# A change to a kernel

A Trainium2 kernel in raw Bass. Each change is traced through the code before it is run; then its result is given, and at the end why.

## The inputs

From the reference program:

~~~python
kernel_name = 'mk_macaron_d2_jaxref_r8_f95d7f'
~~~

The reference program's inputs, by name, type and shape:

~~~text
L0_attn_x: float32 [32, 256, 128]
L0_attn_Wq: float32 [128, 128]
L0_attn_bq: float32 [128]
L0_attn_Wd: float32 [128, 32]
L0_attn_bd: float32 [32]
L0_attn_Wu: float32 [32, 256]
L0_attn_bu: float32 [256]
L0_attn_Wo: float32 [128, 128]
L0_attn_bo: float32 [128]
L0_ffn_weight: float32 [128, 128]
L0_ffn_aux_weight1: float32 [128, 128]
L0_ffn_aux_weight2: float32 [128, 128]
L0_ffn_bias: float32 [128]
L1_attn_Q: float32 [64, 128, 16]
L1_attn_K: float32 [64, 128, 16]
L1_attn_V: float32 [64, 128, 16]
L1_attn_W: float32 [128, 64, 16]
L1_ffn_w_freq_real: float32 [128, 128]
L1_ffn_w_freq_imag: float32 [128, 128]
L1_ffn_bias: float32 [128]
~~~

## The kernel

This version passes the check below. Parts that the changes do not touch are left out, as marked.

~~~python
import concourse.bass as bass
import numpy as np
from concourse import mybir
from contextlib import ExitStack
F32 = mybir.dt.float32
F32R = mybir.dt.float32r
BF16 = mybir.dt.bfloat16
ALU = mybir.AluOpType
ACT = mybir.ActivationFunctionType
AX = mybir.AxisListType
B, T, D = 32, 256, 128
P = 128
TILES = B * T // P
BT = T // P
G = 16
GT = TILES // G
GB = B // G
GW = GT * D
H0, R = 16, 32
E0 = D // H0
H, DQ, DV = 16, 64, 64
PAIRS = H // 2
EPS = 1e-5
# ... lines 24 to 30 stand in the diff
        self.i, self.step, self.base = i, step, base
    def __add__(self, n):
        return Count(self.i, self.step, self.base + n)
    __radd__ = __add__
    def __sub__(self, n):
        return self + -n
    def __mul__(self, n):
        return Count(self.i, self.step * n, self.base * n)
    __rmul__ = __mul__
def count(n):
    return n.i * n.step + n.base if isinstance(n, Count) else n
def phases(eng, plan, early={}):
    def turn(stages, t):
        for lead, f in stages:
            if 0 <= t + lead < G:
                f(t + lead, (t + lead) % 2)
    last = (G - LEAD) // 2
    before = []
    for k, stages in enumerate(plan):
        for t in range(-LEAD, 2):
            if t < 0:
                turn(before, G + t)
            if (k, t) in early:
                early[k, t]()
            turn(stages, t)
        with eng.Fori(1, last) as i:
            for j in range(2):
                for lead, f in stages:
                    f(Count(i, 2, j + lead), (j + lead) % 2)
        for t in range(2 * last, G - LEAD):
            if (k, t) in early:
                early[k, t]()
            turn(stages, t)
        before = stages
    for t in range(G - LEAD, G):
        if (k, t) in early:
            early[k, t]()
        turn(before, t)
# ... lines 69 to 76 left out
def has_batch(b):
    return isinstance(b, Count) or b < B
def above_0(n):
    return isinstance(n, Count) or n > 0
def build(nc, x, Wq, bq, Wd, bd, Wu, bu, Wo, bo, W1, W2, W3, ffn_bias, Q, K, V, W, w_re, w_im, fft_bias, dft, out):
    ctx = ExitStack()
    with ctx:
        def sb(name, shape, dt=F32):
            return ctx.enter_context(nc.sbuf_tensor(name, shape, dt))
        def sem(name):
            return ctx.enter_context(nc.semaphore(name))
# ... lines 88 to 90 left out
        ones_bf = sb("ones_bf", [P, 512], BF16)
        head_mask = sb("head_mask", [P, GB, P])
        wq_s = sb("wq_s", [P, D]); wdT_s = sb("wdT_s", [R, D]); wu_s = sb("wu_s", [R, 2 * D])
        bd_s = sb("bd_s", [R, 1]); wo_s = sb("wo_s", [P, D])
# ... lines 95 to 114 stand in the diff
        act_pause = sb("act_pause", [P, 2])
        pause = sb("pause", [P, 7])
        z_bst = sb("z_bst", [P, BT, 6]); z_mv = sb("z_mv", [P, BT, 2]); z_veps = sb("z_veps", [P, BT])
        z_rstd = sb("z_rstd", [P, BT]); z_xn = sb("z_xn", [P, BT * D]); z_xT = sb("z_xT", [P, T])
        xn = sb("xn", [P, 2, GW])
        xT = sb("xT", [P, 2, GW])
        th = sb("th", [P, 2, GW])
        xl_hi = sb("xl_hi", [P, 2, GW], F32R); xl_lo = sb("xl_lo", [P, 2, GW], F32R)
        eq = sb("eq", [P, GW]); rq = sb("rq", [P, GW]); ek = sb("ek", [P, GT, P])
        phq = sb("phq", [P, 2, GW]); phk = sb("phk", [P, GT, P])
        vones = sb("vones", [P, GT, P + 1])
        cbd = sb("cbd", [P, GB, P + H0])
        den = sb("den", [P, GT, H0]); zr = sb("zr", [P, GT, H0])
        y0 = sb("y0", [P, GT, P]); yT0 = sb("yT0", [P, GW])
# ... lines 129 to 134 left out
        vv = space[:, 0:2 * BT * H * DV].rearrange("p (r t n) -> p r t n", r=2, t=BT)
        y_ring = space[:, 2 * BT * H * DV:]
        yT = y_ring.rearrange("p (r a t) -> p r a t", r=2, a=PAIRS)
        ps = ctx.enter_context(nc.psum_tensor("ps", [P, 8, 512], F32))
        in_x = [sem(f"in_x{k}") for k in range(3)]; in_ffn = sem("in_ffn")
        in_small = sem("in_small"); in_bias = sem("in_bias"); in_qk = sem("in_qk"); in_v = sem("in_v"); in_w = sem("in_w")
        pool_const = sem("pool_const");
        su_pe = sem("su_pe"); su_ev = sem("su_ev"); su_row = sem("su_row"); bias_ready = sem("bias_ready")
# ... lines 143 to 149 stand in the diff
        ctx_done = sem("ctx_done"); cbd_ready = sem("cbd_ready"); nd_done = sem("nd_done")
        den_ready = sem("den_ready"); zr_ready = sem("zr_ready"); y0_ready = sem("y0_ready"); y0t_done = sem("y0t_done"); yT0_ready = sem("yT0_ready")
        qk_done = sem("qk_done"); qk_out = sem("qk_out"); qkhi_ready = sem("qkhi_ready"); qklo_ready = sem("qklo_ready")
        s_done = sem("s_done"); max_ready = sem("max_ready"); exp_ready = sem("exp_ready")
        rinv_ready = sem("rinv_ready"); pn_ready = sem("pn_ready"); pt_done = sem("pt_done")
        pTa_ready = sem("pTa_ready"); pTb_ready = sem("pTb_ready")
        pv_done = sem("pv_done"); y_ready = sem("y_ready")
        v_done = sem("v_done"); v_ready = sem("v_ready"); w_done = sem("w_done")
        xhi_ready = sem("xhi_ready"); xlo_ready = sem("xlo_ready")
        z_stats_done = sem("z_stats_done"); z_mv_ready = sem("z_mv_ready"); z_veps_ready = sem("z_veps_ready")
        z_rstd_ready = sem("z_rstd_ready"); z_xn_ready = sem("z_xn_ready"); z_tr_done = sem("z_tr_done")
        z_xT_ready = sem("z_xT_ready"); out_ready = sem("out_ready"); out_done = sem("out_done")
# ... lines 162 to 164 left out
        def xg(g, t=0, n=GT):
            return x_all[:, bass.ds(count(g * GW + t * D), n * D)]
        def xb(b, t=0, n=BT):
            return x_all[:, bass.ds(count(b * (BT * D) + t * D), n * D)]
        LIN_Q, LIN_KV, LIN_C, LIN_N, LIN_O = 1, 2, 4, 5, 7
        kv = ps[:, LIN_KV:LIN_KV + 2, :].rearrange("p b (t n) -> p (b t) n", n=2 * P)
        num_den = ps[:, LIN_N:LIN_N + 2, :].rearrange("p b (t n) -> p (b t) n", n=2 * P)
        BANK_OUT = 5
        def y_turned(g):
            return LIN_O if isinstance(g, int) and g == G - 1 else 0
        BANK_QK, BANK_S, BANK_X, BANK_T, BANK_Y = 0, 1, 5, 6, 7
        FIRST_X_BANK, FIRST_V_BANKS = BANK_Y, (BANK_X, BANK_T)
        FFN1, LIN, FFN2, SPEC1 = range(4)
        SOFT = 4 * G
# ... lines 179 to 185 left out
        def _(sp):
# ... lines 187 to 190 left out
            for loaded, g0, g1 in zip(in_x, X_LOADS, X_LOADS[1:]):
                if g0 == X_LOADS[2]:
                    for dst, src in ((bd_s[:], bd.unsqueeze(1)), (wdT_s[:], Wd), (wu_s[:], Wu), (wq_s[:], Wq), (wo_s[:], Wo),
# ... lines 194 to 196 left out
            sp.dma_start(qk_weights[:, 0:H * DQ], Q).then_inc(in_qk, 16)
            sp.dma_start(qk_weights[:, H * DQ:], K).then_inc(in_qk, 16)
            sp.dma_start(v_weights, V).then_inc(in_v, 16)
            sp.dma_start(out_weights, W).then_inc(in_w, 16)
            with sp.Fori(0, G) as i:
                g = Count(i)
                sp.wait_ge(out_ready, count(GB * g + GB))
                sp.dma_start(out[bass.ds(count(g * GB), GB)].rearrange("b (t p) d -> p (b t) d", p=P),
                             xg(g).rearrange("p (t d) -> p t d", d=D)).then_inc(out_done, 16)
            sp.wait_ge(out_done, 16 * G)
        @block.gpsimd
        def _(pool):
            nc.gpsimd.memset(ident[:], 0.0).then_inc(pool_step, 1)
            nc.gpsimd.memset(mask[:], 0.0).then_inc(pool_step, 1)
# ... lines 211 to 216 stand in the diff
            pool.wait_ge(pool_step, 3)
            nc.gpsimd.affine_select(out=ident[:], in_=ident[:], compare_op=ALU.not_equal, fill=1.0, base=0,
                                    pattern=[[-1, P]], channel_multiplier=1).then_inc(pool_const, 1)
            nc.gpsimd.affine_select(out=mask[:], in_=mask[:], compare_op=ALU.is_ge, fill=MASKED, base=P,
                                    pattern=[[-1, T]], channel_multiplier=1).then_inc(pool_const, 1)
            hm = head_mask[:].rearrange("p a (h e) -> p (a h) e", e=E0)
            nc.gpsimd.affine_select(out=hm, in_=hm, compare_op=ALU.is_ge, fill=0.0, base=0,
                                    pattern=[[0, GB], [-E0, H0], [0, E0]], channel_multiplier=1).then_inc(pool_step, 1)
            pool.wait_ge(pool_step, 4)
# ... lines 226 to 232 stand in the diff
                if w == GT and above_0(n - 1):
# ... lines 234 to 249 stand in the diff
                nc.gpsimd.tensor_tensor(pr[:, buf, :, 0, :], pr[:, buf, :, 0, :],
                                        r[:, :, 0:1].to_broadcast([P, 2, P]), ALU.mult)
                nc.gpsimd.tensor_tensor(pr[:, buf, :, 1:3, :].rearrange("p h b k -> p h (b k)"),
                                        pr[:, buf, :, 1:3, :].rearrange("p h b k -> p h (b k)"),
                                        r[:, :, 1:2].to_broadcast([P, 2, 2 * P]), ALU.mult).then_inc(pn_ready, 1)
            def z_inv_std(b):
# ... lines 256 to 271 stand in the diff
            z_inv_std(B - 1)
        @block.vector
        def _(dve):
            nc.vector.memset(bias_bf[:], 0.0)
            nc.vector.memset(kvrow[:], 0.0)
            steps = [0]
            def rowstep(ins):
                steps[0] += 1
                ins.then_inc(su_row, 1)
                dve.wait_ge(su_row, count(steps[0]))
            def split(cur, at, n):
                for part in range(3):
                    piece = bias_bf[32 * part:32 * part + 1, at:at + n]
                    rowstep(nc.vector.tensor_copy(piece, cur))
                    if part < 2:
                        nxt = rest[:, part, 0:n]
                        rowstep(nc.vector.tensor_copy(nxt, piece))
                        rowstep(nc.vector.tensor_tensor(nxt, cur, nxt, ALU.subtract))
# ... lines 290 to 297 stand in the diff
                nc.vector.tensor_tensor(wkv_lo[:], ps[:, 4, 0:2 * D], wkv_hi[:].bitcast(F32), ALU.subtract)
                nc.vector.tensor_tensor(wq_lo[:], wq_s[:], wq_hi[:].bitcast(F32), ALU.subtract).then_inc(wlin_ready, 1)
                dve.wait_ge(su_pe, 4)
                bu_kv = rows[0:1, KV_B:KV_B + 2 * D].rearrange("p (h s e) -> p s h e", s=2, e=E0)
                for s in range(2):
                    rowstep(nc.vector.tensor_tensor(kvrow[:, s * D:(s + 1) * D].rearrange("p (h e) -> p h e", e=E0),
                                                    ps[0:1, 7, s * D:(s + 1) * D].rearrange("p (h e) -> p h e", e=E0),
                                                    bu_kv[:, s], ALU.add))
                rowstep(nc.vector.tensor_scalar(kvrow[:, 0:D], kvrow[:, 0:D], 1.0, None, ALU.add))
                split(kvrow[:], KV_B, 2 * D)
                nc.vector.memset(rest[:, 0, 0:1], 0.0).then_inc(bias_ready, 1)
            def stats(n, xs, w, j, x_at):
                if above_0(x_at):
                    dve.wait_ge(x_ready, count(x_at))
# ... lines 312 to 316 left out
                for t in range(w):
                    last = nc.vector.bn_aggr(mv[:, j, t, :], bst[:, j, t, :])
                last.then_inc(mv_ready, 1)
            def normalise(n, xs, w, j):
                dve.wait_ge(rstd_ready, count(n + 1))
                if above_0(n - 1):
                    dve.wait_ge(tr_done, count(n - 1))
                for t in range(w):
                    last = nc.vector.tensor_scalar(xn[:, j, t * D:(t + 1) * D], xs(t), mv[:, j, t, 0:1],
                                                   rstd[:, j, t:t + 1], ALU.subtract, ALU.mult)
                last.then_inc(xn_ready, 1)
            def g_stats(phase):
                def f(g, j):
                    if phase == FFN1 and isinstance(g, int) and g in X_LOADS:
                        dve.wait_ge(in_x[X_LOADS.index(g)], 16)
                    stats(g + phase * G, lambda t: xg(g, t, 1), GT, j, 0 if phase == FFN1 else g + ((phase - 1) * G + 1))
                return f
            def g_norm(phase):
                return lambda g, j: normalise(g + phase * G, lambda t: xg(g, t, 1), GT - ACT_TILES[phase], j)
# ... lines 336 to 343 stand in the diff
                    dve.wait_ge(done, count(g + (base + 1)))
                    nc.vector.tensor_tensor(xg(g), ps[:, bank(j), :], xg(g), ALU.add).then_inc(x_ready, 1)
                return f
# ... lines 347 to 352 left out
            def phi_q(g, j):
# ... lines 354 to 356 left out
                nc.vector.scalar_tensor_tensor(out=phq[:, j, :], in0=eq[:], scalar=1.0, in1=rq[:],
                                               op0=ALU.min, op1=ALU.add).then_inc(phq_ready, 1)
            def x_lin_low(g, j):
                dve.wait_ge(xT_ready, count(g + (G + 1)))
                if isinstance(g, Count) or g >= 2:
# ... lines 362 to 364 left out
            def context_mask(g, j):
# ... lines 366 to 368 left out
                c = ps[:, LIN_C, :].rearrange("p (b n) -> p b n", b=GB)
                nc.vector.tensor_tensor(cbd[:, :, 0:P], c[:, :, 0:P], head_mask[:], ALU.mult)
                nc.vector.tensor_tensor(cbd[:, :, P:], head_mask[:].rearrange("p b (h e) -> p b h e", e=E0)[:, :, :, 0],
# ... lines 372 to 378 stand in the diff
                if above_0(g):
                    dve.wait_ge(y0t_done, count(g))
                nc.vector.tensor_tensor(y0[:].rearrange("p t (h e) -> p t h e", e=E0),
                                        num_den[:, :, 0:P].rearrange("p t (h e) -> p t h e", e=E0),
                                        zr[:].unsqueeze(3).to_broadcast([P, GT, H0, E0]), ALU.mult).then_inc(y0_ready, 1)
            def ln_soft_stats(b, j):
                stats(b + SOFT, lambda t: xb(b, t, 1), BT, j, 4 * G if above_0(b - 1) else 3 * G + 1)
            def ln_soft_norm(b, j):
                normalise(b + SOFT, lambda t: xb(b, t, 1), BT, j)
            def x_low(b, j, bank=BANK_X):
# ... lines 389 to 421 left out
            def values_copy(b, j, c):
# ... lines 423 to 426 left out
                nc.vector.tensor_copy(vv[:, j, c % 2, 512 * (c // 2):512 * (c // 2) + 512], ps[:, BANK_X, :]).then_inc(v_ready, 1)
            def add_z(b, w_after=None):
                dve.wait_ge(w_done, count(b + 1 if w_after is None else w_after))
# ... lines 430 to 436 stand in the diff
                for t in range(BT):
                    last = nc.vector.bn_stats(z_bst[:, t, :], xb(b, t, 1))
                last.then_inc(z_stats_done, 1)
                dve.wait_ge(z_stats_done, count(b + 1))
                nc.vector.memset(pause[:, 5:6], 0.0)
                for t in range(BT):
                    last = nc.vector.bn_aggr(z_mv[:, t, :], z_bst[:, t, :])
                last.then_inc(z_mv_ready, 1)
            def z_norm(b, t):
# ... lines 446 to 449 left out
                nc.vector.tensor_scalar(z_xn[:, t * D:(t + 1) * D], xb(b, t, 1), z_mv[:, t, 0:1],
                                        z_rstd[:, t:t + 1], ALU.subtract, ALU.mult).then_inc(z_xn_ready, 1)
            def qk_weights_low(s):
                dve.wait_ge(su_hi, 2 * s + 2)
                at = slice(s * H * DQ, (s + 1) * H * DQ)
                nc.vector.scalar_tensor_tensor(out=wqk_lo[:, s, :], in0=qk_weights[:, at], scalar=QK_SCALES[s],
                                               in1=wqk_hi[:, s, :].bitcast(F32), op0=ALU.mult, op1=ALU.subtract).then_inc(su_lo, 1)
# ... lines 457 to 459 left out
            def first_norm():
                ln_soft_norm(0, 0)
                ln_soft_stats(1, 1)
# ... lines 463 to 470 stand in the diff
            x_low(0, 0, FIRST_X_BANK)
            qk_low(0, 0)
            qk_low(1, 1)
            mask_scores(0, 0)
            mask_scores(1, 1)
            def batch(b, jb, first=False, last=False):
                for p in range(0, PAIRS, 2):
# ... lines 478 to 481 left out
                    if p == LN_TURN and has_batch(b + 2):
                        ln_soft_stats(b + 2, jb)
                    if p == Z_TURN and not first:
                        z_stats(b - 1)
                    if p == X_TURN and not last:
                        x_low(b + 1, 1 - jb)
                    if p == 0:
                        values_copy(b, jb, 2)
                    if p == V_TURN and not last:
                        values_copy(b + 1, 1 - jb, 0)
# ... lines 492 to 521 left out
        def _(act):
            for done, dst, src in ((in_bias, rows[:, FFN_B:FFN_B + D], ffn_bias.unsqueeze(0)), (in_small, bq_col[:], bq.unsqueeze(1)),
                                   (in_bias, rows[:, FFT_B:FFT_B + D], fft_bias.unsqueeze(0)),
                                   (in_bias, rows[:, BO_B:BO_B + D], bo.unsqueeze(0)), (in_bias, rows[:, KV_B:KV_B + 2 * D], bu.unsqueeze(0))):
                act.dma_start(dst, src).then_inc(done, 16)
            act.wait_ge(su_pe, 1)
            nc.scalar.copy(w23[:], ps[:, 2, 0:D]).then_inc(su_ev, 1)
            act.wait_ge(su_pe, 2)
            nc.scalar.copy(wc[:], ps[:, 3, 0:D]).then_inc(su_ev, 1)
            def small_out():
                act.wait_ge(su_pe, 3)
                nc.scalar.copy(abT[:, 0, :], ps[:, 3, 0:D])
                nc.scalar.mul(abT[:, 1, :], ps[:, 3, D:2 * D], -1.0).then_inc(su_ev, 1)
# ... lines 535 to 541 stand in the diff
                    at = slice(512 * i, 512 * i + 512)
                    nc.scalar.mul(wqk_hi[:, s, at], qk_weights[:, 1024 * s + 512 * i:1024 * s + 512 * i + 512], QK_SCALES[s]).then_inc(su_hi, 1)
            def v_weights_high():
                act.wait_ge(in_v, 16)
                for i in range(2):
                    at = slice(512 * i, 512 * i + 512)
                    nc.scalar.copy(v_hi[:, at], v_weights[:, at]).then_inc(su_hi, 1)
            def w_out():
                act.wait_ge(in_w, 16)
                for i in range(2):
                    nc.scalar.mul(wz[:, 4 * i:4 * i + 4, :].rearrange("p h d -> p (h d)"), out_weights[:, 512 * i:512 * i + 512],
                                  OUT_SCALE).then_inc(su_ev, 1)
            def act_norm(phase):
                def f(g, j):
                    n = g + phase * G
                    act.wait_ge(shift_ready, count(n + 1))
                    if above_0(n - 1):
                        act.wait_ge(tr_done, count(n - 1))
                    nc.scalar.copy(act_pause[:, j:j + 1], shift[:, j, 0:1])
                    for t in range(GT - ACT_TILES[phase], GT):
                        last = nc.scalar.activation(xn[:, j, t * D:(t + 1) * D], xg(g, t, 1), ACT.Identity,
                                                    bias=shift[:, j, t:t + 1], scale=rstd[:, j, t:t + 1])
                    last.then_inc(xn_act_ready, 1)
                return f
            def xT_out(phase):
                def f(g, j):
                    act.wait_ge(tr_done, count(g + (phase * G + 1)))
                    if phase == LIN and (isinstance(g, Count) or g >= 2):
                        act.wait_ge(q_done, count(g - 1))
                        act.wait_ge(kv_done, count(g - 1))
                    else:
                        if above_0(g + (phase * G - 1)):
                            act.wait_ge(mm_done, count(g + (phase * G - 1)))
                    if phase == LIN:
                        nc.scalar.copy(xl_hi[:, j, :], ps[:, 0, :]).then_inc(xT_ready, 1)
                    else:
                        nc.scalar.copy(xT[:, j, :], ps[:, j, :]).then_inc(xT_ready, 1)
                return f
            def tanh(phase, k):
                def f(g, j):
                    act.wait_ge(mm_done, count(g + (phase * G + 1)))
                    if above_0(g + (phase * G - 1)):
# ... lines 584 to 589 stand in the diff
                    act.wait_ge(phk_ready, count(g))
                nc.scalar.activation(ek[:], kv[:, :, 0:P], ACT.Exp, bias=-1.0).then_inc(ek_ready, 1)
            def values_lin(g, j):
                if above_0(g):
                    act.wait_ge(ctx_done, count(g))
                nc.scalar.copy(vones[:, :, 0:P], kv[:, :, P:2 * P]).then_inc(v0_ready, 1)
# ... lines 596 to 601 left out
            def y0T_out(g, j):
                act.wait_ge(y0t_done, count(g + 1))
                act.wait_ge(mm_done, count(g + G))
                nc.scalar.copy(yT0[:], ps[:, y_turned(g), :]).then_inc(yT0_ready, 1)
# ... lines 606 to 612 stand in the diff
                act.wait_ge(tr_done, count(b + (SOFT + 1)))
                if above_0(2 * PAIRS * (b - 1)):
                    act.wait_ge(s_done, count(2 * PAIRS * (b - 1)))
                nc.scalar.copy(x_hi[:, j, :], ps[:, bank, 0:T]).then_inc(xhi_ready, 1)
            def qk_whole(n):
# ... lines 618 to 621 left out
                nc.scalar.copy(qk_raw[:], ps[:, BANK_QK, :]).then_inc(qk_out, 1)
            def qk_high_even(n, evens):
# ... lines 624 to 626 left out
                nc.scalar.copy(qk_hi[:, 0], qk_raw[:, P:]).then_inc(qkhi_ready, 1)
            def qk_high_odd(n):
# ... lines 629 to 631 left out
                nc.scalar.copy(qk_odd[:], ps[:, BANK_QK, :].rearrange("p (s k) -> p s k", s=2)[:, :, 0:P])
                nc.scalar.copy(qk_hi[:, 1], ps[:, BANK_QK, P:]).then_inc(qkhi_ready, 1)
# ... lines 634 to 648 left out
            def probs_T(n, j):
# ... lines 650 to 652 left out
                nc.scalar.copy(pT[:, j].rearrange("p h b q -> p (h b q)")[:, 512:768], ps[:, BANK_Y, j * T:(j + 1) * T]).then_inc(pTb_ready, 1)
            def values_out(b, j, c, bank=BANK_X):
# ... lines 655 to 658 left out
                nc.scalar.copy(vv[:, j, c % 2, 512 * (c // 2):512 * (c // 2) + 512], ps[:, bank, :]).then_inc(v_ready, 1)
            def y_out(b, jb, p, first=False):
# ... lines 661 to 664 left out
                if at > 0:
                    nc.scalar.copy(y_ring[:, (at - 1) * T:(at + 1) * T], ps[:, BANK_Y, :]).then_inc(y_ready, 1)
                else:
                    if not first:
                        nc.scalar.copy(yT[:, 1, PAIRS - 1, :], ps[:, BANK_Y, 0:T])
                    nc.scalar.copy(yT[:, 0, 0, :], ps[:, BANK_Y, T:2 * T]).then_inc(y_ready, 1)
            def last_y_out():
                act.wait_ge(pv_done, B * PAIRS)
                nc.scalar.copy(yT[:, 1, PAIRS - 1, :], ps[:, BANK_Y, 0:T]).then_inc(y_ready, 1)
            def z_xT_out(b, w_after=None):
# ... lines 675 to 677 left out
                nc.scalar.copy(z_xT[:], ps[:, BANK_X, T:2 * T]).then_inc(z_xT_ready, 1)
# ... lines 679 to 722 left out
        def _(pe):
            mm, tr = nc.tensor.matmul, nc.tensor.transpose
# ... lines 725 to 727 left out
            mm(ps[:, 2, 0:D], w123_s[:, 1, :], w123_s[:, 2, :], start=True, stop=True).then_inc(su_pe, 1)
            pe.wait_ge(su_ev, 1)
            mm(ps[:, 3, 0:D], w123_s[:, 0, :], w23[:], start=True, stop=True).then_inc(su_pe, 1)
            pe.wait_ge(su_ev, 2)
            def small_products():
# ... lines 733 to 737 left out
                mm(ps[:, 3, D:2 * D], wre_s[:], nsin, start=False, stop=True, skip_group_check=True).then_inc(su_pe, 1)
                pe.wait_ge(su_ev, 3)
# ... lines 740 to 744 left out
                mm(ps[:, 2, D:2 * D], abT[:, 1, :], sin, start=False, stop=True, skip_group_check=True).then_inc(su_pe, 1)
            def transpose(phase):
                def f(g, j):
                    n = g + phase * G
                    pe.wait_ge(xn_ready, count(g + (phase * G + 1)))
                    pe.wait_ge(xn_act_ready, count(n + 1))
                    if phase == LIN and above_0(g):
                        pe.wait_ge(xllo_ready, count(g))
                        if above_0(g - 2):
                            pe.wait_ge(yT0_ready, count(g - 2))
                    elif phase == FFN2 and isinstance(g, int) and g == 0:
                        pe.wait_ge(xllo_ready, G)
                        pe.wait_ge(yT0_ready, G - 1)
                    elif phase == LIN or isinstance(g, int) and g == 0:
                        if above_0(n):
                            pe.wait_ge(xT_ready, count(n))
                    elif above_0(n - 1):
                        pe.wait_ge(xT_ready, count(n - 1))
                    if phase == FFN2 and isinstance(g, int) and g == 1:
                        pe.wait_ge(eq_ready, G)
                    for t in range(GT):
                        last = tr(ps[:, 0 if phase == LIN else j, t * P:(t + 1) * P], xn[:, j, t * D:(t + 1) * D], ident[:])
                    last.then_inc(tr_done, 1)
                return f
            def bias_rows(at, n):
                return bias_bf[:, at:at + n].unsqueeze(1).to_broadcast([P, 512 // n, n])
            def product(phase, w, bias, freed, before):
                def f(g, j):
                    pe.wait_ge(xT_ready, count(g + (phase * G + 1)))
                    if phase == FFN1 and isinstance(g, int) and g == 0:
                        pe.wait_ge(bias_ready, 1)
                    if phase == FFN2 and isinstance(g, int) and g == 0:
                        pe.wait_ge(y0_ready, G)
                    if above_0(g + (before - 1)):
                        pe.wait_ge(freed, count(g + (before - 1)))
                    bank = ps[:, BANK_OUT + j, :]
                    mm(bank.rearrange("p (t d) -> p t d", d=D), ones_bf[:, 0:P], bias_rows(bias, D), start=True, stop=False,
                       skip_group_check=True)
                    for t in range(GT):
                        last = mm(bank[:, t * D:(t + 1) * D], xT[:, j, t * P:(t + 1) * P], w, start=False, stop=True,
                                  skip_group_check=True)
                    last.then_inc(mm_done, 1)
                return f
            def keys_values(g, j):
# ... lines 789 to 792 left out
                if isinstance(g, int) and g == 0:
                    pe.wait_ge(su_ev, 4)
                    pe.wait_ge(wlin_ready, 1)
                    pe.wait_ge(bias_ready, 2)
                for k in range(2):
                    bank = ps[:, LIN_KV + k, :]
                    mm(bank.rearrange("p (t d) -> p t d", d=2 * D), ones_bf[:, 0:P], bias_rows(KV_B, 2 * D), start=True, stop=False,
                       skip_group_check=True)
# ... lines 801 to 806 left out
            def queries(g, j):
# ... lines 808 to 812 left out
                mm(o, wq_lo[:], xl_hi[:, j, :], start=False, stop=True, skip_group_check=True).then_inc(q_done, 1)
# ... lines 814 to 822 left out
            def lin_outputs(g, j):
                pe.wait_ge(cbd_ready, count(g + 1))
                pe.wait_ge(phq_ready, count(g + 1))
                if isinstance(g, int) and g == 0:
                    pe.wait_ge(th_ready, G)
                if above_0(g):
                    pe.wait_ge(y0_ready, count(g))
                for t in range(GT):
                    last = mm(num_den[:, t, 0:P + H0], phq[:, j, t * P:(t + 1) * P], cbd[:, t // BT, :],
                              start=True, stop=True, skip_group_check=True)
                last.then_inc(nd_done, 1)
            def y0_transpose(g, j):
                pe.wait_ge(y0_ready, count(g + 1))
                if y_turned(g) == LIN_O:
                    pe.wait_ge(x_ready, count(g + G))
                else:
                    pe.wait_ge(xllo_ready, count(g + 3) if isinstance(g, Count) else min(g + 3, G))
                for t in range(GT):
                    last = tr(ps[:, y_turned(g), t * P:(t + 1) * P], y0[:, t, :], ident[:])
                last.then_inc(y0t_done, 1)
            def lin_project_out(g, j):
                pe.wait_ge(yT0_ready, count(g + 1))
                pe.wait_ge(x_ready, count(g + G))
                mm(ps[:, LIN_O, :].rearrange("p (t d) -> p t d", d=D), ones_bf[:, 0:P], bias_rows(BO_B, D), start=True, stop=False,
                   skip_group_check=True)
                for t in range(GT):
                    last = mm(ps[:, LIN_O, t * D:(t + 1) * D], yT0[:, t * P:(t + 1) * P], wo_s[:], start=False, stop=True,
                              skip_group_check=True)
                last.then_inc(mm_done, 1)
            phases(pe, [[(2, transpose(FFN1)), (1, product(FFN1, wc[:], FFN_B, th_ready, 0))],
# ... lines 853 to 859 stand in the diff
                for t in range(BT):
                    last = tr(ps[:, bank, t * P:(t + 1) * P], xn[:, j, t * D:(t + 1) * D], ident[:])
                last.then_inc(tr_done, 1)
            def qk_product(n, p, jb, j):
                of_pair = slice(p * 2 * DQ, (p + 1) * 2 * DQ)
                for s in range(2):
                    o = ps[:, BANK_QK, s * T:(s + 1) * T]
                    mm(o, wqk_hi[:, s, of_pair], x_hi[:, jb, :], start=True, stop=False, skip_group_check=True)
                    mm(o, wqk_hi[:, s, of_pair], x_lo[:, jb, :], start=False, stop=False, skip_group_check=True)
                    last = mm(o, wqk_lo[:, s, of_pair], x_hi[:, jb, :], start=False, stop=True, skip_group_check=True)
                last.then_inc(qk_done, 1)
            def scores(n, jb, j):
# ... lines 872 to 874 left out
                for h in range(2):
                    of_head = slice(h * DQ, (h + 1) * DQ)
                    q, key = (qk_raw[of_head, 0:P], qk_raw[of_head, T:T + P]) if j == 0 else (qk_odd[of_head, 0, :], qk_odd[of_head, 1, :])
                    mm(ps[:, BANK_S + 2 * j + h, 0:P], q, key, start=True, stop=True, skip_group_check=True)
# ... lines 879 to 896 left out
            def values(b, j, c, bank=BANK_X):
# ... lines 898 to 901 left out
                mm(ps[:, bank, :], x_lo[:, j, tok], v_hi[:, at], start=False, stop=True, skip_group_check=True).then_inc(v_done, 1)
            def products(n, p, jb, j, half):
                pe.wait_ge(pTa_ready, count(n + 1))
                pe.wait_ge(pTb_ready, count(n + 1))
                for kt in range(BT):
                    for k in range(2):
                        h = 2 * p + k
                        last = mm(ps[k * DV:(k + 1) * DV, BANK_Y, half * T + kt * P:(half + 1) * T], vv[:, jb, kt, h * DV:(h + 1) * DV],
                                  pT[:, j, k, 0:2, :] if kt == 0 else pT[:, j, k, 2, :], start=(kt == 0), stop=(kt == 1),
                                  skip_group_check=True)
                last.then_inc(pv_done, 1)
            def project_out(b, j, steps, only=False):
                pe.wait_ge(y_ready, count(PAIRS // 2 * (b + 1) + 1))
                for k in range(*steps):
                    t, p = k // PAIRS, k % PAIRS
                    last = mm(ps[:, BANK_X, t * D:(t + 1) * D], yT[:, j, p, t * P:(t + 1) * P], wz[:, p, :],
                              start=(p == 0), stop=(p == PAIRS - 1), skip_group_check=True)
                if (only or not above_0(b)) and steps[1] == BT * PAIRS:
                    last.then_inc(w_done, 1)
            def spectral_transpose(b):
                pe.wait_ge(z_xn_ready, count(BT * b + BT))
                for t in range(BT):
                    last = tr(ps[:, BANK_X, T + t * P:T + (t + 1) * P], z_xn[:, t * D:(t + 1) * D], ident[:])
                last.then_inc(z_tr_done, 1)
# ... lines 926 to 934 stand in the diff
            pe.wait_ge(su_lo, 3)
            pe.wait_ge(su_ev, 6)
            pe.wait_ge(xlo_ready, 1)
            qk_product(0, 0, 0, 0)
            pe.wait_ge(x_ready, 4 * G - 1)
            values(0, 0, 0)
            pe.wait_ge(x_ready, 4 * G)
# ... lines 942 to 946 left out
            def batch(b, jb, first=False, last=False):
                for p in range(PAIRS):
# ... lines 949 to 973 left out
                    if p == V_TURN and not last:
                        pe.wait_ge(xlo_ready, count(b + 2))
                        if not first:
                            pe.wait_ge(x_ready, count(b + SOFT))
                        if above_0(b - 1):
                            pe.wait_ge(out_ready, count(b - 1))
# ... lines 980 to 996 left out
            pe.wait_ge(out_ready, B - 2)
# ... lines 998 to 1002 left out
            pe.wait_ge(out_ready, B - 1)
# ... lines 1004 to 1037 left out
~~~

## The check

Each version is built for the chip and then run in the instruction-level simulator with its race detector on. The run must end, and the outputs must be finite and agree with the reference within bounds. A version can fail by a data race, a semaphore race, a deadlock, NaN or inf, wrong values, a read of memory that it has not written, or a refusal by the build. The simulator fills memory that was never written with NaN and refuses most reads of bytes that still belong to an earlier tile.

## Change 1, to the kernel above

~~~diff
--- before.py
+++ after.py
@@ -24,7 +24,8 @@
 Z_EPS = 1e-6
 MASKED = -3.0e38
 SCORE_SCALE = 1.0 / D
-OUT_SCALE = 1.0 / H
+OUT_SCALE = 2.0 / H
+EPS_2X = 4.0 * EPS
 LEAD = 5
 class Count:
     def __init__(self, i, step=1, base=0):
@@ -95,20 +96,20 @@
         w123_s = sb("w123_s", [P, 3, D]); wre_s = sb("wre_s", [P, D]); wim_s = sb("wim_s", [P, D])
         dft_s = sb("dft_s", [P, 3, D])
         rows = sb("rows", [1, 5 * D])
-        FFN_B, FFT_B, BO_B, KV_B = 0, D, 2 * D, 3 * D
+        FFN_B, FFT_B, BO_B, KV_B, HALF_FFT_B = 0, D, 2 * D, 3 * D, 5 * D
         space = sb("space", [P, 2 * BT * H * DV + 2 * PAIRS * T])
         qk_weights, v_weights, out_weights = space[:, 0:2 * H * DQ], space[:, 2 * H * DQ:3 * H * DQ], space[:, 3 * H * DQ:4 * H * DQ]
         w23 = sb("w23", [P, D]); wc = sb("wc", [P, D])
         wkv_hi = sb("wkv_hi", [P, 2 * D], F32R); wkv_lo = sb("wkv_lo", [P, 2 * D], F32R)
         wq_hi = sb("wq_hi", [P, D], F32R); wq_lo = sb("wq_lo", [P, D], F32R); bq_col = sb("bq_col", [P, 1])
-        abT = sb("abT", [P, 2, D]); circ = sb("circ", [P, D])
-        bias_bf = sb("bias_bf", [P, 5 * D], BF16)
+        abT = sb("abT", [P, 2, D]); circ = sb("circ", [P, D]); half_circ = sb("half_circ", [P, D])
+        bias_bf = sb("bias_bf", [P, 6 * D], BF16)
         kvrow = sb("kvrow", [1, 2 * D])
         rest = sb("rest", [1, 2, 3 * D])
         wqk_hi = sb("wqk_hi", [P, 2, H * DQ], F32R); wqk_lo = sb("wqk_lo", [P, 2, H * DQ], F32R)
         v_hi = sb("v_hi", [P, H * DV], F32R); v_lo = sb("v_lo", [P, H * DV], F32R)
         wz = sb("wz", [P, PAIRS, D])
-        half_neg = sb("half_neg", [P, GT]); eps_t = sb("eps_t", [P, GT])
+        half_neg = sb("half_neg", [P, GT]); eps_t = sb("eps_t", [P, GT]); eps_2x = sb("eps_2x", [P, GT])
         bst = sb("bst", [P, 2, GT, 6]); mv = sb("mv", [P, 2, GT, 2])
         veps = sb("veps", [P, 2, GT]); rstd = sb("rstd", [P, 2, GT]); minus_1 = sb("minus_1", [P, GT])
         neg_mean = sb("neg_mean", [P, 2, GT]); shift = sb("shift", [P, 2, GT])
@@ -143,7 +144,7 @@
         su_hi = sem("su_hi"); su_lo = sem("su_lo")
         stats_done = sem("stats_done"); mv_ready = sem("mv_ready")
         pool_step = sem("pool_step"); rstd_ready = sem("rstd_ready")
-        shift_ready = sem("shift_ready"); neg_mean_ready = sem("neg_mean_ready")
+        x_part_ready = sem("x_part_ready"); veps_ready = sem("veps_ready"); shift_ready = sem("shift_ready"); neg_mean_ready = sem("neg_mean_ready")
         xn_ready = sem("xn_ready"); xn_act_ready = sem("xn_act_ready"); tr_done = sem("tr_done"); xT_ready = sem("xT_ready"); xllo_ready = sem("xllo_ready"); wlin_ready = sem("wlin_ready")
         mm_done = sem("mm_done"); th_ready = sem("th_ready"); x_ready = sem("x_ready")
         q_done = sem("q_done"); kv_done = sem("kv_done"); ek_ready = sem("ek_ready"); eq_ready = sem("eq_ready"); v0_ready = sem("v0_ready"); phk_ready = sem("phk_ready"); phq_ready = sem("phq_ready")
@@ -211,6 +212,7 @@
             nc.gpsimd.memset(head_mask[:], 1.0).then_inc(pool_step, 1)
             nc.gpsimd.memset(half_neg[:], -0.5)
             nc.gpsimd.memset(eps_t[:], EPS)
+            nc.gpsimd.memset(eps_2x[:], EPS_2X)
             nc.gpsimd.memset(minus_1[:], -1.0)
             nc.gpsimd.memset(ones_bf[:], 1.0)
             nc.gpsimd.memset(vones[:], 1.0)
@@ -226,7 +228,7 @@
             nc.gpsimd.affine_select(out=hm, in_=hm, compare_op=ALU.is_ge, fill=0.0, base=E0 - 1,
                                     pattern=[[0, GB], [E0, H0], [0, E0]], channel_multiplier=-1).then_inc(pool_const, 1)
             POOL0 = 4
-            def inv_std(n, j, w):
+            def inv_std(n, j, w, eps, step):
                 pool.wait_ge(mv_ready, count(n + 1))
                 if above_0(n - 1):
                     pool.wait_ge(xn_ready, count(n - 1))
@@ -234,16 +236,34 @@
                     pool.wait_ge(xn_act_ready, count(n - 1))
                 if w == GT:
                     nc.gpsimd.tensor_tensor(neg_mean[:, j, :], mv[:, j, :, 0], minus_1[:], ALU.mult).then_inc(neg_mean_ready, 1)
-                nc.gpsimd.tensor_tensor(veps[:, j, 0:w], mv[:, j, 0:w, 1], eps_t[:, 0:w], ALU.add).then_inc(pool_step, 1)
-                pool.wait_ge(pool_step, count(n + (POOL0 + 1)))
+                nc.gpsimd.tensor_tensor(veps[:, j, 0:w], mv[:, j, 0:w, 1], eps[:, 0:w], ALU.add).then_inc(pool_step, 1)
+                pool.wait_ge(pool_step, count(step + (POOL0 + 1)))
                 nc.gpsimd.tensor_tensor(rstd[:, j, 0:w], veps[:, j, 0:w], half_neg[:, 0:w], ALU.pow).then_inc(rstd_ready, 1)
                 if w == GT:
                     pool.wait_ge(rstd_ready, count(n + 1))
                     pool.wait_ge(neg_mean_ready, count(n + 1))
                     nc.gpsimd.tensor_tensor(shift[:, j, :], neg_mean[:, j, :], rstd[:, j, :], ALU.mult).then_inc(shift_ready, 1)
             def g_inv_std(phase):
-                return lambda g, j: inv_std(g + phase * G, j, GT)
-            phases(pool, [[(5, g_inv_std(phase))] for phase in (FFN1, LIN, FFN2, SPEC1)])
+                return lambda g, j: inv_std(g + phase * G, j, GT, eps_t if phase == FFN1 else eps_2x, g + phase * G)
+            def power(phase):
+                def f(g, j):
+                    n = g + phase * G
+                    pool.wait_ge(veps_ready, count(g + ((phase - 2) * G + 1)))
+                    pool.wait_ge(xn_ready, count(n - 1))
+                    pool.wait_ge(xn_act_ready, count(n - 1))
+                    nc.gpsimd.tensor_tensor(rstd[:, j, :], veps[:, j, :], half_neg[:], ALU.pow).then_inc(rstd_ready, 1)
+                return f
+            def add_th(phase, k):
+                def f(g, j):
+                    pool.wait_ge(th_ready, count(g + (k * G + 1)))
+                    pool.wait_ge(x_part_ready, count(g + ((phase - 2) * G + 1)))
+                    if isinstance(g, int) and g == 0:
+                        pool.wait_ge(x_ready, phase * G)
+                    nc.gpsimd.tensor_tensor(xg(g, 1, GT - 1), xg(g, 1, GT - 1), th[:, j, D:], ALU.add).then_inc(x_ready, 1)
+                return f
+            phases(pool, [[(5, g_inv_std(FFN1))], [(5, g_inv_std(LIN))], [(0, add_th(FFN2, 1)), (5, power(FFN2))],
+                          [(0, add_th(SPEC1, 2)), (5, power(SPEC1))]],
+                   early={(3, G - 2): lambda: inv_std(SOFT, 0, BT, eps_2x, 2 * G), (3, G - 1): lambda: inv_std(SOFT + 1, 1, BT, eps_2x, 2 * G + 1)})
             def scale_probs(n, j, buf):
                 pool.wait_ge(rinv_ready, count(n + 1))
                 r = rinv[:, j, :].rearrange("p (h q) -> p h q", h=2)
@@ -256,16 +276,14 @@
                 pool.wait_ge(z_mv_ready, count(b + 1))
                 if above_0(b):
                     pool.wait_ge(z_xn_ready, count(BT * b))
-                nc.gpsimd.tensor_tensor(z_veps[:], z_mv[:, :, 1], eps_t[:, 0:BT], ALU.add).then_inc(z_veps_ready, 1)
+                nc.gpsimd.tensor_tensor(z_veps[:], z_mv[:, :, 1], eps_2x[:, 0:BT], ALU.add).then_inc(z_veps_ready, 1)
                 pool.wait_ge(z_veps_ready, count(b + 1))
                 nc.gpsimd.tensor_tensor(z_rstd[:], z_veps[:], half_neg[:, 0:BT], ALU.pow).then_inc(z_rstd_ready, 1)
-            inv_std(SOFT, 0, BT)
-            inv_std(SOFT + 1, 1, BT)
             def batch(b, jb, first=False, last=False):
                 for p in range(PAIRS):
                     scale_probs(b * PAIRS + p, p % 2, pr_of(p))
                     if p == LN_TURN and has_batch(b + 2):
-                        inv_std(b + (SOFT + 2), jb, BT)
+                        inv_std(b + (SOFT + 2), jb, BT, eps_2x, b + (2 * G + 2))
                     if p == Z_TURN and not first:
                         z_inv_std(b - 1)
             batches(pool, batch)
@@ -290,8 +308,9 @@
                         cur = nxt
             def bias_parts():
                 dve.wait_ge(in_bias, 16 * BIAS_LOADS)
-                rowstep(nc.vector.tensor_scalar(rows[:, FFT_B:FFT_B + D], rows[:, FFT_B:FFT_B + D], 0.5, None, ALU.mult))
+                rowstep(nc.vector.tensor_scalar(rows[:, BO_B:BO_B + D], rows[:, BO_B:BO_B + D], 2.0, None, ALU.mult))
                 split(rows[:, 0:3 * D], 0, 3 * D)
+                nc.vector.tensor_scalar(bias_bf[:, HALF_FFT_B:HALF_FFT_B + D], bias_bf[:, FFT_B:FFT_B + D], 0.5, None, ALU.mult)
                 nc.vector.memset(kvrow[:, 0:1], 0.0).then_inc(bias_ready, 1)
             def bias_of_keys_values():
                 dve.wait_ge(su_ev, 4)
@@ -336,8 +355,26 @@
             def add_tanh(k):
                 def f(g, j):
                     dve.wait_ge(th_ready, count(g + (k * G + 1)))
-                    nc.vector.scalar_tensor_tensor(out=xg(g), in0=th[:, j, :], scalar=0.5, in1=xg(g),
+                    nc.vector.scalar_tensor_tensor(out=xg(g), in0=xg(g), scalar=2.0, in1=th[:, j, :],
                                                    op0=ALU.mult, op1=ALU.add).then_inc(x_ready, 1)
+                return f
+            def variance(phase):
+                def f(g, j):
+                    dve.wait_ge(mv_ready, count(g + (phase * G + 1)))
+                    nc.vector.tensor_scalar(veps[:, j, :], mv[:, j, :, 1], EPS_2X, None, ALU.add).then_inc(veps_ready, 1)
+                return f
+            def minus_mean(phase):
+                def f(g, j):
+                    n = g + phase * G
+                    dve.wait_ge(rstd_ready, count(n + 1))
+                    dve.wait_ge(xn_act_ready, count(n - 1))
+                    nc.vector.scalar_tensor_tensor(out=shift[:, j, :], in0=mv[:, j, :, 0], scalar=-1.0, in1=rstd[:, j, :],
+                                                   op0=ALU.mult, op1=ALU.mult).then_inc(shift_ready, 1)
+                return f
+            def add_part(k):
+                def f(g, j):
+                    dve.wait_ge(th_ready, count(g + (k * G + 1)))
+                    nc.vector.tensor_tensor(xg(g, 0, 1), xg(g, 0, 1), th[:, j, 0:D], ALU.add).then_inc(x_part_ready, 1)
                 return f
             def add_bank(done, base, bank):
                 def f(g, j):
@@ -372,7 +409,7 @@
                                         c[:, :, P:P + 1].to_broadcast([P, GB, H0]), ALU.mult).then_inc(cbd_ready, 1)
             def z_and_y(g, j):
                 dve.wait_ge(nd_done, count(g + 1))
-                nc.vector.tensor_scalar(den[:], num_den[:, :, P:P + H0], Z_EPS, None, ALU.add).then_inc(den_ready, 1)
+                nc.vector.tensor_scalar(den[:], num_den[:, :, P:P + H0], Z_EPS, 0.5, ALU.add, ALU.mult).then_inc(den_ready, 1)
                 dve.wait_ge(den_ready, count(g + 1))
                 nc.vector.reciprocal(zr[:], den[:]).then_inc(zr_ready, 1)
                 dve.wait_ge(zr_ready, count(g + 1))
@@ -430,7 +467,8 @@
                 nc.vector.tensor_tensor(xb(b), ps[:, BANK_X, 0:BT * D], xb(b), ALU.add).then_inc(x_ready, 1)
             def add_spectral(b, w_after):
                 dve.wait_ge(w_done, count(w_after))
-                nc.vector.tensor_tensor(xb(b), ps[:, BANK_X, BT * D:], xb(b), ALU.add).then_inc(out_ready, 1)
+                nc.vector.scalar_tensor_tensor(out=xb(b), in0=xb(b), scalar=0.5, in1=ps[:, BANK_X, BT * D:],
+                                               op0=ALU.mult, op1=ALU.add).then_inc(out_ready, 1)
             def z_stats(b):
                 dve.wait_ge(x_ready, count(b + (SOFT + 1)))
                 nc.vector.memset(pause[:, 6:7], 0.0)
@@ -463,8 +501,8 @@
             phases(dve, [[(3, g_norm(FFN1)), (5, g_stats(FFN1)), (0, add_tanh(0))],
                          [(1, context_mask), (1, phi_q), (4, g_norm(LIN)), (5, g_stats(LIN)), (3, x_lin_low), (2, phi_k), (1, z_and_y),
                           (0, add_bank(mm_done, G, lambda j: LIN_O))],
-                         [(3, g_norm(FFN2)), (5, g_stats(FFN2)), (0, add_tanh(1))],
-                         [(3, g_norm(SPEC1)), (5, g_stats(SPEC1)), (0, add_bank(mm_done, 3 * G, lambda j: BANK_OUT + j))]],
+                         [(0, add_part(1)), (3, g_norm(FFN2)), (5, g_stats(FFN2)), (4, minus_mean(FFN2)), (5, variance(FFN2))],
+                         [(0, add_part(2)), (3, g_norm(SPEC1)), (5, g_stats(SPEC1)), (4, minus_mean(SPEC1)), (5, variance(SPEC1))]],
                    early={(0, -2): bias_parts, (0, 1): bias_of_keys_values,
                           (1, 1): lambda: qk_weights_low(0), (1, G - LEAD - 1): lambda: qk_weights_low(1), (2, -LEAD): v_weights_low,
                           (3, G - 3): lambda: ln_soft_stats(0, 0), (3, G - 2): first_norm, (3, G - 1): lambda: ln_soft_norm(1, 1)})
@@ -535,7 +573,8 @@
                 act.wait_ge(su_pe, 4)
                 nc.scalar.copy(wkv_hi[:], ps[:, 4, 0:2 * D])
                 nc.scalar.copy(wq_hi[:], wq_s[:])
-                nc.scalar.mul(circ[:], ps[:, 2, D:2 * D], 0.5 / D).then_inc(su_ev, 1)
+                nc.scalar.mul(half_circ[:], ps[:, 2, D:2 * D], 0.5 / D)
+                nc.scalar.mul(circ[:], ps[:, 2, D:2 * D], 1.0 / D).then_inc(su_ev, 1)
             def qk_weights_high(s):
                 act.wait_ge(in_qk, 32)
                 for i in range(2):
@@ -584,6 +623,10 @@
                         act.wait_ge(x_ready, count(g + (phase * G - 1)))
                     nc.scalar.activation(th[:, j, :], ps[:, BANK_OUT + j, :], ACT.Tanh).then_inc(th_ready, 1)
                 return f
+            def spectral_out(g, j):
+                act.wait_ge(mm_done, count(g + (3 * G + 1)))
+                act.wait_ge(x_ready, count(g + (3 * G - 1)))
+                nc.scalar.copy(th[:, j, :], ps[:, BANK_OUT + j, :]).then_inc(th_ready, 1)
             def exp_k(g, j):
                 act.wait_ge(kv_done, count(g + 1))
                 if above_0(g):
@@ -606,7 +649,7 @@
             phases(act, [[(2, xT_out(FFN1)), (3, act_norm(FFN1)), (1, tanh(FFN1, 0))],
                          [(0, y0T_out), (4, act_norm(LIN)), (2, exp_k), (3, xT_out(LIN)), (2, values_lin), (2, exp_q)],
                          [(2, xT_out(FFN2)), (3, act_norm(FFN2)), (1, tanh(FFN2, 1))],
-                         [(2, xT_out(SPEC1)), (3, act_norm(SPEC1))]],
+                         [(2, xT_out(SPEC1)), (3, act_norm(SPEC1)), (1, spectral_out)]],
                    early={(0, 0): small_out, (1, 0): lambda: qk_weights_high(0), (1, 1): lambda: qk_weights_high(1),
                           (1, G - LEAD - 1): v_weights_high, (2, -LEAD): w_out})
             def x_high(b, j, bank=BANK_X):
@@ -853,7 +896,7 @@
                         [(2, keys_values), (3, transpose(LIN)), (0, lin_project_out), (1, lin_outputs), (2, queries), (2, lin_context),
                          (1, y0_transpose)],
                         [(2, transpose(FFN2)), (1, product(FFN2, wc[:], FFN_B, th_ready, G))],
-                        [(2, transpose(SPEC1)), (1, product(SPEC1, circ[:], FFT_B, x_ready, 3 * G))]],
+                        [(2, transpose(SPEC1)), (1, product(SPEC1, circ[:], FFT_B, th_ready, 2 * G))]],
                    early={(0, 0): small_products})
             def x_transpose(b, j, bank=BANK_X):
                 pe.wait_ge(xn_ready, count(b + (SOFT + 1)))
@@ -926,9 +969,9 @@
             def spectral_product(b):
                 o = ps[:, BANK_X, BT * D:]
                 mm(o.rearrange("p (t d) -> p t d", d=D), ones_bf[:, 0:P],
-                   bias_bf[:, FFT_B:FFT_B + D].unsqueeze(1).to_broadcast([P, BT, D]), start=True, stop=False, skip_group_check=True)
+                   bias_bf[:, HALF_FFT_B:HALF_FFT_B + D].unsqueeze(1).to_broadcast([P, BT, D]), start=True, stop=False, skip_group_check=True)
                 for t in range(BT):
-                    last = mm(o[:, t * D:(t + 1) * D], z_xT[:, t * P:(t + 1) * P], circ[:], start=False, stop=True,
+                    last = mm(o[:, t * D:(t + 1) * D], z_xT[:, t * P:(t + 1) * P], half_circ[:], start=False, stop=True,
                               skip_group_check=True)
                 last.then_inc(w_done, 1)
             x_transpose(0, 0, FIRST_X_BANK)
~~~

### Trace

1. The diff, in order.
 - Constants: `OUT_SCALE` becomes 2/H; `EPS_2X` = 4·EPS.
 - Buffers: `half_circ` [P,D], `bias_bf` widened to 6D with `HALF_FFT_B` at 5D, `eps_2x` [P,GT].
 - Semaphores: `x_part_ready`, `veps_ready`.
 - Pool: `inv_std` takes `eps` and `step`; `power` and `add_th` serve FFN2 and SPEC1; the two SOFT `inv_std` calls become early entries; `z_inv_std` uses `eps_2x`.
 - Vector: BO row doubled, FFT row no longer halved, half bias made, `add_tanh` doubles x, new `variance`, `minus_mean`, `add_part`, `den` halved, `add_spectral` halves x, plan changed.
 - Scalar: `half_circ`, `circ` at 1/D, new `spectral_out` into `th`.
 - PE: SPEC1 product freed by `th_ready`; the last spectral product uses the half operands.

2. Is the arithmetic consistent with a doubled x? FFN1 gives 2x+th = 2(x+0.5·th). LayerNorm of 2x has variance 4·var, so eps must be 4·EPS: LIN, FFN2, SPEC1, SOFT and z all take `EPS_2X` or `eps_2x`, and only FFN1 keeps `eps_t`. In LIN, `(den + Z_EPS) * 0.5` doubles `zr` and y0, with BO doubled. FFN2 adds th unscaled, SPEC1 uses 1/D with the full bias, and softmax uses 2/H. The last stage is 0.5·x plus `0.5 / D` and the half bias. Every term carries the right factor.

3. New setup data. `split(rows[:, 0:3 * D], 0, 3 * D)` passes a rowstep after each piece, so the later read of FFT pieces follows waits. Partitions outside 0, 32 and 64 come from the first memset, earlier in the Vector FIFO than instructions already waited on. The half bias precedes the `bias_ready` memset in that strict FIFO. Halving a bf16 value is harmless here. `half_circ` precedes the `circ` instruction that increments `su_ev`, and PE has `pe.wait_ge(su_ev, 6)` before softmax. `eps_2x` is written by Pool before the `affine_select` that makes the fourth `pool_step` increment; its reader is Pool, after `pool.wait_ge(pool_step, 4)`, which covers that write. About 784 bytes are added; the full total cannot be formed from the printed lines.

4. Do the `pool_step` numbers still fit? Setup ends at 4. FFN1 and LIN add 32, giving 36. `inv_std(SOFT, ..., 2 * G)` waits for 32+5 = 37, the next one for 38, and batch 0 for 39. These agree with one increment each.

5. `x_ready` now has two producers. Vector supplies 1..32 and Pool 33..64. `add_th(FFN2)` with g=0 runs in the integer prologue, t=0, and waits `x_ready` 32, so Pool cannot count ahead of Vector. For SPEC1, g=0 waits 48. Vector's `add_z` resumes after `w_done`, and PE waited `x_ready` 64 before its first softmax values. No mixed increments remain.

6. `shift_ready` also changes producer. Pool makes 32 increments; Vector's first `minus_mean` waits `rstd_ready` 33, from the Pool `power(0)` that follows LIN's last `inv_std`. That `inv_std` ended with the shift instruction. LIN's last Scalar wait is 32 and FFN2's first is 33, so the handover stays ordered.

7. `veps` is now written by Vector. FFN2 g=0, t=-5: Vector first runs LIN `g_norm` for g=15, waiting `rstd_ready` 32, so Pool's power reads of both slots are finished. In the middle, g=7 gives n=39: `g_norm` of n=37 in the same turn waits `rstd_ready` 38, so slot 1 has been read. At SPEC1 g=0, n=48, FFN2's norm of n=46 has waited 47. `variance` itself waits `mv_ready`, closing its same-engine read of `bn_aggr` results.

8. Overwrites of `rstd` and `shift`. `power(n)` waits `xn_ready` n-1 and `xn_act_ready` n-1, so both readers of n-2 are done; `minus_mean(n-2)` preceded that norm on Vector. `minus_mean(n)` waits `xn_act_ready` n-1 before replacing the shift of n-2. For n=32 that is 31, LIN's g=14, the last user of slot 0.

9. SOFT `inv_std` has w=BT, so its `if w == GT and above_0(n - 1):` skips the Scalar wait. Could n=64 replace `rstd[:,0,0:2]` while Scalar normalises n=62? Pool waits `mv_ready` 65, produced at Vector t=13 after `add_part` of g=12. That needed `spectral_out` g=12, on Scalar turn 11, listed after `act_norm` g=14. For n=65, Pool's own `add_th` g=13 waited for `spectral_out` g=13, after `act_norm` g=15. The order holds whatever `ACT_TILES` is.

10. The halves of x and `th`. Vector writes tile 0; Pool writes tiles 1..3 and signals `x_ready` after waiting `x_part_ready`, so `x_ready` covers all four. LN reads of the group finish before its transpose, product and th. `spectral_out` waits `x_ready` g+47: g=0 needs 47, releasing th slot 0 from FFN2 g=14; g=2 needs 49, SPEC1 g=0. `th_ready` reaches 33..48, matching `add_part(2)`.

11. PSUM banks 5 and 6. SPEC1 product g waits `th_ready` g+31: g=0 needs FFN2's g=14 evacuated, g=2 needs `spectral_out` g=0. PE's later waits for `x_ready` 63 and 64 imply Scalar finished both banks, since each add depends on th. `mm_done` 3G+g+1 counts four phases correctly.

12. Can a turn cycle? At turn t Pool's `add_th(t)` needs Vector `add_part(t)` and Scalar turn t-1. Pool `power(t+5)` needs Vector turn t and Scalar `act_norm(t+3)`, which needs `minus_mean(t+3)` from Vector turn t-1. That needs `power(t+3)`, Pool turn t-2. `spectral_out(t+1)` needs Pool turn t-1. All edges point back or within an acyclic turn.

13. The tail. Vector t=13 makes SOFT stats 0; Pool t=14 makes rstd 65 before `add_th` 14; Vector's `first_norm` takes it, then makes stats 1 and part 14. Pool t=15 serves n=65 before `add_th` 15, and Vector t=15 normalises before part 15. SOFT stats 0 and 1 need only `x_ready` 49, group 0. No mutual wait appears.

14. Operand legality. Pool's new operands are all SBUF. `add_spectral` has one PSUM input, `in1`, and one SBUF input. Vector's inputs start at partition 0. Scalar may read PSUM and write `th` in SBUF.

15. No fault was found. The riskiest new access is Pool's early write of `rstd` for SOFT without a direct Scalar wait; it is closed by `dve.wait_ge(th_ready, ...)` in `add_part`, ahead of `mv_ready`. Residual risk sits in the unseen lines and the SBUF total. The forecast is a pass.

Verdict before the run: it passes the check (chance of passing: 85 in 100).

### Result

The version passed the check. It also gave the right result on a Trainium2 chip.

## Why change 1 passed

A near version deadlocked:

~~~text
DeadlockException: Deadlock detected!
simulate(): machine quiescent with 22 timeline(s) still parked — deadlock:
  core 0 I-2292: parked on SemWait { wait: SyncWait { sync_type: semaphore, id: 119, ant_name: Some("rstd_ready"), wait_mode: sem_ge_imm, wait_value: Some(65), wait_reg: None }, receive_overhead_ns: 11 }
  core 0 I-4336: parked on SemWait { wait: SyncWait { sync_type: semaphore, id: 126, ant_name: Some("tr_done"), wait_mode: sem_ge_imm, wait_value: Some(65), wait_reg: None }, receive_overhead_ns: 8 }
[cut]
~~~

From that version to this one:

~~~diff
--- before.py
+++ after.py
@@ -263,5 +263,6 @@
                 return f
             phases(pool, [[(5, g_inv_std(FFN1))], [(5, g_inv_std(LIN))], [(0, add_th(FFN2, 1)), (5, power(FFN2))],
-                          [(0, add_th(SPEC1, 2)), (5, power(SPEC1))]])
+                          [(0, add_th(SPEC1, 2)), (5, power(SPEC1))]],
+                   early={(3, G - 2): lambda: inv_std(SOFT, 0, BT, eps_2x, 2 * G), (3, G - 1): lambda: inv_std(SOFT + 1, 1, BT, eps_2x, 2 * G + 1)})
             def scale_probs(n, j, buf):
                 pool.wait_ge(rinv_ready, count(n + 1))
@@ -279,6 +280,4 @@
                 pool.wait_ge(z_veps_ready, count(b + 1))
                 nc.gpsimd.tensor_tensor(z_rstd[:], z_veps[:], half_neg[:, 0:BT], ALU.pow).then_inc(z_rstd_ready, 1)
-            inv_std(SOFT, 0, BT, eps_2x, 2 * G)
-            inv_std(SOFT + 1, 1, BT, eps_2x, 2 * G + 1)
             def batch(b, jb, first=False, last=False):
                 for p in range(PAIRS):
~~~

The easiest place to break is the end of SPEC1. `first_norm`, an early entry at t = G - 2 = 14, runs `ln_soft_norm(0, 0)` and waits for `rstd_ready` 65. In `phases`, early entries run before `turn(before, t)`, so that wait precedes `add_part` for g=14.

Pool's `add_th` for g=14 needs `x_part_ready` 14+17 = 31, which that `add_part` produces. The SPEC1 powers bring `rstd_ready` only to 64. The 65th comes from `inv_std(SOFT, ...)`, now in Pool's `early={(3, G - 2): ...`, ahead of `add_th` 14. Its own input, `mv_ready` 65, comes from `ln_soft_stats(0, 0)` at Vector t=13. The entry at t=15 does the same for n=65, before `add_th` 15.

The near version called both SOFT `inv_std` after Pool's `phases`. Pool then waits for `x_part_ready` 31, while Vector waits for `rstd_ready` 65, which only Pool's later code gives.

The message shows I-2292 parked on `rstd_ready` 65, likely Vector's normalise. I-4336 on `tr_done` 65 is likely the downstream softmax transpose wait. Pool's own wait is not in the printed part of the message. The deciding rule comes from the code: each engine's waits are met in program order, and the old placement closed a cycle.

The trace in hindsight. Steps 12 and 13 decided it; step 13 names the order Pool rstd 65, `first_norm`, part 14, then `add_th` 14, which is what the near version lacked.

Step 5 is false in "PE waited x_ready 64 before its first softmax values". The code has `pe.wait_ge(x_ready, 4 * G - 1)`, that is 63, before `values(0, 0, 0)`, and 64 only after it.

The recounts of `pool_step` 37, 38 and 39, of `rstd_ready` 32, 38 and 47, and of the 784 bytes hold. The build settles the space total left open in step 3. The simulator run finds no race in the two-producer handovers, and the chip run gave the right result.

To carry over. When part of an elementwise add moves to another engine inside a phased schedule, check that engine's work placed after the phases: if the first engine waits for it inside the last turns, before producing what the moved add needs, the two engines deadlock.
